# Cross-attention with residual, then a thresholded top-8 mixture of SiLU experts

A Trainium2 kernel in raw Bass, and a series of changes to it. Each change is traced through the code, then its result is given.

The first block carries four groups of 512 tokens through normalisation and attention, the first three of them also through output projection, and begins the routing. `pipeline` runs each step with a lead of 0, 1 or 2 groups: rounds -2 and -1 fill the pipe, a `Fori` makes two trips, and two rounds drain it. The tensor engine projects and transposes into the PSUM buffers `F2`, `M2` and `S4`, the scalar engine copies high parts and evaluates functions, the vector engine makes low parts, norms and softmax sums, and GpSimd handles `y_lo` and the scaling of `prob`; counting semaphores, some credited through `AHEAD`, order them. The weights land in `w_raw` by two loads (`s_wq`, `s_w`), have their Q and K columns centred (`s_centred`), are copied to `w_hi` and `wo_hi` (`s_w_hi`) and subtracted into `w_lo` and `wo_lo` (`s_w_lo`) by functions in `setup`, and later buffers share bytes with `w_raw`. The second block streams 24 chunks of expert weights per group and runs the last group's late steps between chunks.

## The inputs

The reference program's inputs, by name, type and shape:

~~~text
x: float32 [32, 64, 256]
ctx_1024: float32 [32, 64, 128]
L0_xattn_Wq: float32 [256, 256]
L0_xattn_bq: float32 [256]
L0_xattn_Wk: float32 [128, 256]
L0_xattn_bk: float32 [256]
L0_xattn_Wv: float32 [128, 256]
L0_xattn_bv: float32 [256]
L0_xattn_Wkv_dca: float32 [128, 512]
L0_xattn_bkv_dca: float32 [512]
L0_xattn_qn_w: float32 [16]
L0_xattn_qn_b: float32 [16]
L0_xattn_kn_w: float32 [16]
L0_xattn_kn_b: float32 [16]
L0_xattn_kn_dca_w: float32 [16]
L0_xattn_kn_dca_b: float32 [16]
L0_xattn_Wo: float32 [256, 256]
L0_xattn_bo: float32 [256]
L0_ffn_gate_weight: float32 [32, 256]
L0_ffn_gate_up_proj: float32 [32, 192, 256]
L0_ffn_down_proj: float32 [32, 256, 96]
L0_ffn_layer_alpha: float32 []
~~~

## The kernel

This version passes the check below. Parts that the changes do not touch are left out, as marked.

~~~python
import numpy as np
import concourse.bass as bass
from concourse import mybir
from concourse.bass import ds
F32 = mybir.dt.float32
F32R = mybir.dt.float32r
ALU = mybir.AluOpType
ACT = mybir.ActivationFunctionType
AX = mybir.AxisListType.X
P = 128
BATCH, SEQ, D = 32, 64, 256
TOKENS = BATCH * SEQ
CTX, DCA = 128, 16
MAIN = SEQ - DCA
HEADS, HD = 16, 16
HC = HEADS // 2
RT = 4
EXPERTS, INTER, TOP_K = 32, 96, 8
TAU = 0.05
LN_EPS, HEAD_EPS = 1e-5, 1e-6
GROUP = 512
GROUPS = TOKENS // GROUP
PAIRS = GROUP // P
KC = D // P
CHUNKS = EXPERTS * INTER // P
SLOTS = 3
CREDIT = 3
LAG = 2
ROUTER_AT = 5
AHEAD_SPLIT = 4
W_Q, B_Q, PART_K = 0, 512, 768
W_KM, W_KD, B_K, PART_V = 768, 1024, 1280, 1536
W_VM, W_VD, B_V, W_O, B_O, W_G, W_END = 1536, 1792, 2048, 2304, 2816, 3072, 3136
C_ID, C_ODD, C_ALL, C_KIND, C_END = 0, 128, 130, 258, 386
PAR_QW, PAR_QB, PAR_K, PAR_ALPHA, PAR_END = 0, 1, 2, 6, 7
def build(nc, x, yT, w_attn, consts, params, w_up, w_down, out, c_dram):
    place = [nc.sbuf_base + (-nc.sbuf_base) % 64]
    top = nc.sbuf_usable_end
    def at(cursor, name, shape, dt=F32):
        size = int(np.prod(shape[1:])) * 4
        t = nc.alloc_sbuf_tensor_at(name, shape, dt, offset=cursor[0])
        cursor[0] += size + (-size) % 32
        assert cursor[0] <= top, (name, cursor[0], top)
        return t
    x2_hi = at(place, "x2_hi", [P, KC, TOKENS], F32R)
    x2_lo = at(place, "x2_lo", [P, KC, TOKENS], F32R)
    x1 = at(place, "x1", [P, GROUPS * PAIRS, D])
# ... lines 48 to 63 left out
    a1 = [place[0]]
    w_hi = at(a1, "w_hi", [P, W_O], F32R)
    w_lo = at(a1, "w_lo", [P, W_O], F32R)
    ones_kind = at(a1, "ones_kind", [P, P], F32R)
    y_raw = at(a1, "y_raw", [P, TOKENS])
# ... lines 69 to 75 left out
    prob = [at(a1, f"prob{i}", [P, HEADS, SEQ]) for i in range(2)]
    w_raw = at(raw_at, "w_raw", [P, W_END])
    assert raw_at[0] <= a1[0]
    v_diag = at(a1, "v_diag", [P, 2 * PAIRS, HC, 2, HD])
# ... lines 80 to 89 left out
    kn = at(both, "kn", [P, PAIRS, D])
    wo_hi = at(both, "wo_hi", [P, W_END - W_O], F32R)
    wo_lo = at(both, "wo_lo", [P, W_END - W_O], F32R)
    ones_all = at(both, "ones_all", [P, P], F32R)
    par = at(both, "par", [P, PAR_END])
# ... lines 95 to 105 left out
    F2 = nc.alloc_psum_tensor("F2", [P, 2, 512], F32)
    M2 = nc.alloc_psum_tensor("M2", [P, 2, 512], F32)
    S4 = nc.alloc_psum_tensor("S4", [P, 4, 512], F32)
    CT = S4[0:EXPERTS, 3, :]
    LATE = S4[:, 2:4, :]
    LAST = GROUPS - 1
    PER = dict(
        x_in=16, var1=1, seed1=1, xn=4, xT=2, x_hi=2, x_lo=2, y_hi=2, y_lo=2, q=2, k=2,
        q_sq=2, k_sq=2, ssq=4, seed2=2, qn=2, kn=2, qT=2, kT=2, qT_sb=2, k_diag=2, v=4, v_diag=4,
        s=4, s_sub=4, s_exp=4, s_rcp=4, prob=4, pT=8, pT_sb=8, ctx=4, c_hi=2, c_lo=2, o=2, res=2, var2=1,
        seed3=1, xn2=4, x2T=2, x2_hi=2, x2_lo=2, logitT=1, logitT_sb=1, logit=1, l_sub=1, l_exp=1, kept=1, comb=1, keep=32,
        dve=0,
    )
    sems = {n: nc.alloc_semaphore(f"s_{n}") for n in PER}
    s_cT, s_c_sb, s_c_out = (nc.alloc_semaphore(n) for n in ("s_cT", "s_c_sb", "s_c_out"))
    s_const, s_y_raw, s_wq, s_w, s_centred, s_w_hi, s_w_lo, s_ones, s_zero_y, s_raw, s_ln, s_hold, s_late_ln, s_late_dve = (
        nc.alloc_semaphore(n) for n in
        ("s_const", "s_y_raw", "s_wq", "s_w", "s_centred", "s_w_hi", "s_w_lo", "s_ones", "s_zero_y", "s_raw", "s_ln",
         "s_hold", "s_late_ln", "s_late_dve"))
    DVE_LINKS = 27
    LN_PER = 4
    AHEAD = dict(v=1, s=1, s_sub=1, ctx=1, res=1, l_sub=1, qT=1, v_diag=1 + 1, prob=1, o=1 + 2, keep=1)
    def per_group(engine, g):
        def wait(name, n):
            assert n > 0 or n + AHEAD[name] > 0
            engine.wait_ge(sems[name], g * PER[name] + n + AHEAD.get(name, 0))
        return wait
    def splits(hi, lo):
        return ((hi, 0), (hi, 1), (lo, 0))
    def pipeline(engine, steps, *chains, setup={}, late=(), between={}):
        for g in (-2, -1):
            for step, lead in steps:
                if g + lead >= 0:
                    step(g + lead)
                    if g + lead == 0 and step in setup:
                        setup[step]()
        before = [c.n for c in chains]
        with engine.Fori(0, GROUPS - 2) as g:
            for c in chains:
                c.base = g * c.per_round
            for step, lead in steps:
                step(g + lead)
            for c, n in zip(chains, before):
                assert c.n - n == c.per_round, (c.n - n)
        for c, n in zip(chains, before):
            c.base, c.n = 0, n + (GROUPS - 2) * c.per_round
        for g in (GROUPS - 2, GROUPS - 1):
            for step, lead in steps:
                if g + lead < GROUPS and not (g == LAST and step in late):
                    step(g + lead)
                for further, group in between.get((g, step), ()):
                    further(group)
    class Chain:
# ... lines 159 to 164 left out
        def need(self, n):
            self.engine.wait_ge(self.sem, self.base + n)
# ... lines 167 to 173 left out
    def tensor_steps(pe, o_banks, x2_banks):
        T = nc.tensor
# ... lines 176 to 179 left out
        def project(dst_banks, bias, w_col, name):
            hi, lo = (wo_hi, wo_lo) if name == "o" else (w_hi, w_lo)
            for j in range(2):
                if name == "o":
# ... lines 184 to 192 left out
        def transposes(wait, name_in, per, src, dst, name_out, free=None):
            for c in range(KC):
                if free:
                    free(c)
                for p in range(PAIRS):
                    if c == 0 and p % per == 0:
                        wait(name_in, p // per + 1)
                    ins = T.transpose(dst[:, c, p * P:(p + 1) * P], src[:, p, c * P:(c + 1) * P], ident)
                ins.then_inc(sems[name_out], 1)
        wait_o = [None]
        def project_o(g):
            wait_o[0] = per_group(pe, g)
            wait_o[0]("s_sub", 4)
            project(o_banks, B_O - W_O, 0, "o")
        def x2_transposes(g):
            transposes(per_group(pe, g), "xn2", 1, kn, x2_banks, "x2T")
        def logits(g):
            wait = per_group(pe, g)
            wait("x2_lo", 2)
            for c in range(KC):
                w = slice(W_G - W_O + c * EXPERTS, W_G - W_O + (c + 1) * EXPERTS)
                ins = split_product(x2_banks[0:EXPERTS, 0, :], (wo_hi[:, w], wo_lo[:, w]),
                                    (f_hi[:, c, :], f_lo[:, c, :]), c == 0, c == KC - 1)
            ins.then_inc(sems["logitT"], 1)
        def logit_transposes(g):
            per_group(pe, g)("logitT_sb", 1)
            pe.sem_inc(s_hold, 1)
# ... lines 220 to 223 left out
        def combined_transposes(g):
            pe.wait_ge(sems["comb"], g + 1)
            if g:
                pe.wait_ge(s_c_sb, g)
            for p in range(PAIRS):
                ins = T.transpose(CT[:, p * P:(p + 1) * P], combined[:, g * PAIRS + p, :], ident)
            ins.then_inc(s_cT, 1)
        return (split_product, project, transposes), (project_o, x2_transposes, logits, logit_transposes, combined_transposes)
    def scalar_steps(act, lns, x2_banks):
        A = nc.scalar
        def seed(src, tmp, dst, scale, eps_col, name):
            lns.link(A.activation(tmp, src, ACT.Ln, scale=scale, bias=eps[:, eps_col:eps_col + 1]))
            A.activation(dst, tmp, ACT.Exp, scale=-0.5).then_inc(sems[name], 1)
        def seed3(g):
            wait = per_group(act, g)
            wait("var2", 1)
            seed(mv[:, 1, :, 1], ln[:, 1, :], rl[:, 1, :], 1.0, 0, "seed3")
        def x2_high(g):
            wait = per_group(act, g)
            for c in range(KC):
                wait("x2T", c + 1)
                A.activation(f_hi[:, c, :], x2_banks[:, c, :], ACT.Copy).then_inc(sems["x2_hi"], 1)
        def copy_logits(g):
            per_group(act, g)("logitT", 1)
            A.activation(experts_major, x2_banks[0:EXPERTS, 0, :], ACT.Copy).then_inc(sems["logitT_sb"], 1)
        def logit_exp(g):
            wait = per_group(act, g)
            wait("l_sub", 1)
            A.activation(rt[:, 0], rt[:, 0], ACT.Exp).then_inc(sems["l_exp"], 1)
        def copy_combined(g, dst):
            act.wait_ge(s_cT, g + 1)
            A.activation(dst, CT, ACT.Copy).then_inc(s_c_sb, 1)
        return seed, (seed3, x2_high, copy_logits, logit_exp), copy_combined
    def vector_steps(dve, chain, o_banks, x2_banks):
        V = nc.vector
# ... lines 259 to 277 left out
        def apply_norm(dst, g, i, wait, var_name, seed_name, out_name):
# ... lines 279 to 281 left out
            for p in range(PAIRS):
                V.tensor_scalar(dst[:, p, :], x1[:, ds(g * PAIRS + p, 1), :].rearrange("p a d -> p (a d)"),
                                mv[:, i, p, 0:1], rl[:, i, p:p + 1], ALU.subtract, ALU.mult)\
                    .then_inc(sems[out_name], 1)
        def residual(g):
            wait = per_group(dve, g)
            for j in range(2):
# ... lines 289 to 293 left out
            moments(g, 1, "var2")
        def norm2(g):
            apply_norm(kn, g, 1, per_group(dve, g), "var2", "seed3", "xn2")
        def x2_low(g):
            wait = per_group(dve, g)
            for c in range(KC):
# ... lines 300 to 302 left out
        L = x2_banks[:, 1, 0:PAIRS * EXPERTS].rearrange("p (a e) -> p a e", e=EXPERTS)
        wide = [P, PAIRS, EXPERTS]
        def col(i):
            return r1[:, i, :].unsqueeze(2).broadcast_to(wide)
        def router_max(g):
            wait = per_group(dve, g)
            wait("logit", 1)
# ... lines 310 to 313 left out
        alpha = par[:, PAR_ALPHA:PAR_ALPHA + 1]
        def router_keep(g):
            per_group(dve, g)("l_exp", 1)
            V.tensor_copy(combined[:, ds(g * PAIRS, PAIRS), :], rt[:, 0]).then_inc(sems["kept"], 1)
        def of_group(g):
            return combined[:, g * PAIRS:(g + 1) * PAIRS, :]
        def router_top(g):
# ... lines 321 to 337 left out
            V.tensor_scalar(active, weight, alpha, TAU, ALU.mult, ALU.is_ge)
            chain.need(in_top)
        def router_fallback(g):
            e = of_group(g)
            lk(V.tensor_reduce(r1[:, 2, :], scaled, axis=AX, op=ALU.max))
            in_top = chain.mark(V.tensor_tensor(is_max, scaled, r1[:, 2, :].unsqueeze(2)
                                                .broadcast_to([P, PAIRS, TOP_K]), ALU.is_equal))
            V.tensor_scalar(r1[:, 3, :], r1[:, 2, :], TAU, None, ALU.is_lt)
            chain.need(in_top)
            in_top = chain.mark(V.tensor_tensor(is_max, is_max, top, ALU.mult))
            V.scalar_tensor_tensor(active, marked, 0.0, active, ALU.is_lt, ALU.mult)
            chain.need(in_top)
            lk(V.tensor_reduce(candidate[:, :, 0:1], is_max, axis=AX, op=ALU.max))
            hold()
# ... lines 352 to 354 left out
        def router_weights(g):
# ... lines 356 to 361 left out
            V.tensor_tensor(of_group(g), active, col(4), ALU.mult).then_inc(sems["comb"], 1)
        return (newton, moments, apply_norm), (residual, norm2, x2_low, router_max, router_keep, router_top, router_fallback, router_weights)
    with nc.Block() as block:
        @block.sync
        def _(sp):
            for name, n in AHEAD.items():
                sp.sem_inc(sems[name], n)
            sp.dma_start(x1[:, 0:PAIRS, :], x[:, 0:PAIRS, :]).then_inc(sems["x_in"], 16)
            sp.dma_start(con[:], consts).then_inc(s_const, 16)
            sp.dma_start(par[:], params).then_inc(s_const, 16)
            sp.dma_start(y_raw[:], yT).then_inc(s_y_raw, 16)
            for g in range(1, GROUPS):
                sp.wait_ge(sems["x_in"], 16 * g)
                sp.dma_start(x1[:, g * PAIRS:(g + 1) * PAIRS, :], x[:, g * PAIRS:(g + 1) * PAIRS, :])\
                    .then_inc(sems["x_in"], 16)
            for i in range(4):
                n = CHUNKS // 4
                sp.dma_start(up_raw[:, i * n:(i + 1) * n], w_up[:, i * n:(i + 1) * n]).then_inc(s_raw, 16)
            with sp.Fori(0, LAST) as g:
                keep_x2(sp, g)
            sp.wait_ge(s_c_sb, 1)
            sp.dma_start(c_dram[:, 0:GROUP], c_first).then_inc(s_c_out, 16)
            sp.wait_ge(sems["keep"], 32 * LAST + AHEAD["keep"])
        kinds = ((0, MAIN), (MAIN, SEQ))
        @block.gpsimd
        def _(pool):
            G = nc.gpsimd
            G.memset(v_diag[:], 0.0)
            for t in (*y_hi, *y_lo):
                last = G.memset(t[:].bitcast(F32), 0.0)
            last.then_inc(s_zero_y, 1)
            pool.wait_ge(s_zero_y, 1)
            pool.wait_ge(s_y_raw, 16)
            def context_low(g):
                wait = per_group(pool, g)
                y = y_raw[:, ds(g * GROUP, GROUP)].rearrange("p (a b s) -> p a b s", b=2, s=SEQ)
                for i, (a, b) in enumerate(kinds):
                    wait("y_hi", i + 1)
                    for t, n in ((0, 2), (2, 1)):
                        ins = G.tensor_tensor(y_lo[i][:, :, t:t + n, a:b], y[:, :, 0:n, a:b],
                                              y_hi[i][:, :, t:t + n, a:b].bitcast(F32), ALU.subtract)
                    ins.then_inc(sems["y_lo"], 1)
            def normalise(p):
                def step(g):
                    wait = per_group(pool, g)
                    wait("s_rcp", p + 1)
                    for i, (a, b) in enumerate(kinds):
                        t = prob[p % 2][:, :, a:b]
                        ins = G.tensor_tensor(t, t, sm[:, p % 2, i, :].unsqueeze(2).broadcast_to([P, HEADS, b - a]),
                                              ALU.mult)
                    ins.then_inc(sems["prob"], 1)
                return step
            pipeline(pool, [(context_low, 1), (normalise(2), 0), (normalise(3), 0), (normalise(0), 1),
                            (normalise(1), 1)])
        @block.scalar
        def _(act):
            A = nc.scalar
            act.dma_start(w_raw[:, 0:PART_K], w_attn[:, 0:PART_K]).then_inc(s_wq, 16)
            act.dma_start(w_raw[:, PART_K:], w_attn[:, PART_K:]).then_inc(s_w, 16)
            A.preload_act_table_set("natural_log_exp_and_others")
            act.wait_ge(s_const, 32)
            A.activation(ones_all[:], con[:, C_ALL:C_ALL + P], ACT.Copy).then_inc(s_ones, 1)
            A.activation(ones_kind[:], con[:, C_KIND:C_KIND + P], ACT.Copy).then_inc(s_ones, 1)
            def raw_weights_read():
                act.wait_ge(s_w_lo, 4)
            def weights_high():
                act.wait_ge(s_centred, 1)
                A.activation(w_hi[:, 0:PART_K], w_raw[:, 0:PART_K], ACT.Copy).then_inc(s_w_hi, 1)
                act.wait_ge(s_centred, 2)
                A.activation(w_hi[:, PART_K:PART_V], w_raw[:, PART_K:PART_V], ACT.Copy).then_inc(s_w_hi, 1)
                A.activation(w_hi[:, PART_V:], w_raw[:, PART_V:W_O], ACT.Copy)
                A.activation(wo_hi[:], w_raw[:, W_O:], ACT.Copy).then_inc(s_w_hi, 1)
                act.wait_ge(s_y_raw, 16)
                act.wait_ge(s_zero_y, 1)
            lns = Chain(act, s_ln, 4)
            seed, late, copy_combined = scalar_steps(act, lns, M2)
            seed3, x2_high, copy_logits, logit_exp = late
            def context_high(g):
                wait = per_group(act, g)
                y = y_raw[:, ds(g * GROUP, GROUP)].rearrange("p (a b s) -> p a b s", b=2, s=SEQ)
                wait("v", 0)
                for i, (a, b) in enumerate(kinds):
                    for t, n in ((0, 2), (2, 1)):
                        ins = A.activation(y_hi[i][:, :, t:t + n, a:b], y[:, :, 0:n, a:b], ACT.Copy)
                    ins.then_inc(sems["y_hi"], 1)
            def seed1(g):
                wait = per_group(act, g)
                wait("var1", 1)
                seed(mv[:, 0, :, 1], ln[:, 0, :], rl[:, 0, :], 1.0, 0, "seed1")
            def x_high(g):
                wait = per_group(act, g)
                wait("o", -2)
                for c in range(KC):
                    wait("xT", c + 1)
                    A.activation(f_hi[:, c, :], F2[:, c, :], ACT.Copy).then_inc(sems["x_hi"], 1)
            def squares(i):
                def step(g):
                    wait = per_group(act, g)
                    name = "qk"[i]
                    for j in range(2):
                        wait(name, j + 1)
                        if i:
                            wait("ssq", j + 1)
                        A.activation(sq[j][:], F2[:, j, :], ACT.Square).then_inc(sems[name + "_sq"], 1)
                return step
            def seed2(i):
                def step(g):
                    wait = per_group(act, g)
                    wait("ssq", 2 * i + 2)
                    seed(ss[:, i, :], nw[:, 0, :], rs[:, i, :], 1.0 / HD, 1, "seed2")
                return step
# ... lines 473 to 489 left out
            def diagonal_v(p):
                def step(g):
                    wait = per_group(act, g)
                    wait("v", p + 1)
                    wait("ctx", 0)
                    v = F2[:, p % 2, :].rearrange("p (t h e d) -> p t h e d", t=2, e=2, d=HD)
                    A.activation(v_diag[0:SEQ, 2 * p:2 * p + 2, :, 0, :], v[0:SEQ, :, :, 0, :], ACT.Copy)
                    A.activation(v_diag[SEQ:P, 2 * p, :, 1, :], v[SEQ:P, 1, :, 1, :], ACT.Copy)
                    A.activation(v_diag[SEQ:P, 2 * p + 1, :, 1, :], v[SEQ:P, 0, :, 1, :], ACT.Copy).then_inc(sems["v_diag"], 1)
                return step
            def exps(p):
                def step(g):
                    wait = per_group(act, g)
                    wait("s_sub", p + 1)
                    t = prob[p % 2][:].rearrange("p h s -> p (h s)")
                    A.activation(t, t, ACT.Exp, scale=HD ** -0.5).then_inc(sems["s_exp"], 1)
                return step
            def copy_pT(p, j):
                def step(g):
                    wait = per_group(act, g)
                    wait("ctx", max(p - 1, 0))
                    wait("pT", 2 * p + j + 1)
                    A.activation(pT[p % 2][:, 4 * j:4 * j + 4, :].rearrange("p a b -> p (a b)"),
                                 M2[:, 0, :], ACT.Copy).then_inc(sems["pT_sb"], 1)
                return step
            def ctx_high(j):
                def step(g):
                    wait = per_group(act, g)
                    wait("ctx", 2 * j + 2)
                    wait("keep", 0)
                    A.activation(f_hi[:, :, j * 256:(j + 1) * 256].rearrange("p c (a t) -> p a c t", t=P),
                                 M2[:, 1, :].rearrange("p (a c t) -> p a c t", c=KC, t=P), ACT.Copy)\
                        .then_inc(sems["c_hi"], 1)
                return step
            pipeline(act, [
                (squares(0), 1), (copy_pT(0, 0), 0), (copy_pT(0, 1), 0), (seed2(0), 1), (copy_pT(1, 0), 0),
                (context_high, 1), (exps(2), 0), (copy_pT(1, 1), 0), (queries, 1), (ctx_high(0), 0),
                (exps(3), 0), (squares(1), 1), (copy_pT(2, 0), 0), (seed2(1), 1), (copy_pT(2, 1), 0),
                (copy_pT(3, 0), 0), (copy_pT(3, 1), 0), (ctx_high(1), 0), (seed1, 2), (keys, 1), (diagonal_v(0), 1), (diagonal_v(1), 1), (diagonal_v(2), 1), (diagonal_v(3), 1),
                (seed3, 0), (x_high, 2), (exps(0), 1), (x2_high, 0), (copy_logits, 0), (logit_exp, 0), (exps(1), 1)], lns, setup={x_high: weights_high, context_high: raw_weights_read}, late=late)
            copy_combined(0, c_first)
        @block.vector
        def _(dve):
            V = nc.vector
            chain = Chain(dve, sems["dve"], DVE_LINKS)
            lk = chain.link
            (newton, moments, apply_norm), late = vector_steps(dve, chain, S4, M2)
            residual, norm2, x2_low, router_max, router_keep, *router = late
            V.memset(r8[:, 4], -3.0)
            V.memset(eps[:, 0:1], LN_EPS)
            V.memset(eps[:, 1:2], HEAD_EPS)
            dve.wait_ge(s_zero_y, 1)
            def centre(a, b):
                n = (b - a) // HD
                v = w_raw[:, a:b].rearrange("p (h d) -> p h d", d=HD)
                mean = ss[:, 0, 0:n]
                lk(V.tensor_reduce(mean, v, axis=AX, op=ALU.add))
                lk(V.tensor_scalar(mean, mean, 1.0 / HD, None, ALU.mult))
                V.tensor_tensor(v, v, mean.unsqueeze(2).broadcast_to([P, n, HD]), ALU.subtract).then_inc(s_centred, 1)
            def weights_low(hi, lo, a, b, made, bias, base=0):
                dve.wait_ge(s_w_hi, made)
                t, c = slice(a - base, b - base), slice(bias - base, bias - base + D)
                lk(V.tensor_tensor(lo[:, t], w_raw[:, a:b], hi[:, t].bitcast(F32), ALU.subtract))
                for r in (32, 96):
                    ins = V.tensor_copy(hi[r:r + 1, c], lo[r:r + 1, c])
                ins.then_inc(s_w_lo, 1)
            def centre_queries():
                dve.wait_ge(s_wq, 16)
                centre(0, PART_K)
            def prepare_weights():
                weights_low(w_hi, w_lo, 0, PART_K, 1, B_Q)
                dve.wait_ge(s_const, 32)
                for e in range(2):
                    V.tensor_scalar(par_k[:, e, :], par[:, PAR_K:PAR_K + 4], con[:, C_ODD + e:C_ODD + e + 1], None,
                                    ALU.mult)
                dve.wait_ge(s_w, 16)
                dve.wait_ge(s_centred, 1)
                centre(PART_K, PART_V)
                weights_low(w_hi, w_lo, PART_K, PART_V, 2, B_K)
            def prepare_further_weights():
                weights_low(w_hi, w_lo, PART_V, W_O, 3, B_V)
                weights_low(wo_hi, wo_lo, W_O, W_END, 3, B_O, W_O)
            def norm1(g):
                wait = per_group(dve, g)
                wait("x_in", 16)
                moments(g, 0, "var1")
            def norm1_apply(g):
                wait = per_group(dve, g)
                wait("qT", 0)
                apply_norm(xn, g, 0, wait, "var1", "seed1", "xn")
            def x_low(c):
                def step(g):
                    wait = per_group(dve, g)
                    wait("x_hi", c + 1)
                    V.tensor_tensor(f_lo[:, c, :], F2[:, c, :], f_hi[:, c, :].bitcast(F32), ALU.subtract)\
                        .then_inc(sems["x_lo"], 1)
                return step
            def square_sums(i):
                def step(g):
                    wait = per_group(dve, g)
                    for j in range(2):
                        wait("qk"[i] + "_sq", j + 1)
                        V.tensor_reduce(ss[:, i, j * 32:(j + 1) * 32], sq[j][:].rearrange("p (h d) -> p h d", d=HD),
                                        axis=AX, op=ALU.add).then_inc(sems["ssq"], 1)
                return step
            def head_norm(i):
                dst, name = ((xn, "qn"), (kn, "kn"))[i]
                def step(g):
                    wait = per_group(dve, g)
                    wait("seed2", i + 1)
                    newton(ss[:, i, :], 1.0 / HD, HEAD_EPS, rs[:, i, :], PAIRS * HEADS)
                    for j in range(2):
                        V.tensor_tensor(dst[:, 2 * j:2 * j + 2, :].rearrange("p a (h d) -> p (a h) d", d=HD),
                                        F2[:, j, :].rearrange("p (h d) -> p h d", d=HD),
                                        rs[:, i, 32 * j:32 * j + 32].unsqueeze(2).broadcast_to([P, 32, HD]), ALU.mult)\
                            .then_inc(sems[name], 1)
                return step
            def keys_read(g):
                per_group(dve, g)("kT", 2)
            def subtract_max(p):
                def step(g):
                    wait = per_group(dve, g)
                    wait("s", p + 1)
                    wait("pT", 2 * (p - 1)) if p >= 2 else None
                    wait("s_sub", max(p - 1, 0))
                    S = S4[:, :, 0:256].rearrange("p r (h s) -> p r h s", s=SEQ)
                    four = prob[p % 2][:].rearrange("p (r h) s -> p r h s", r=RT)
                    for i, (a, b) in enumerate(kinds):
                        ins = V.tensor_reduce(mx[:, p % 2, i, :].rearrange("p (r h) -> p r h", r=RT), S[:, :, :, a:b],
                                              axis=AX, op=ALU.max)
                    lk(ins)
                    for i, (a, b) in enumerate(kinds):
                        m = mx[:, p % 2, i, :].rearrange("p (r h) -> p r h", r=RT).unsqueeze(3)
                        ins = V.tensor_tensor(four[:, :, :, a:b], S[:, :, :, a:b],
                                              m.broadcast_to([P, RT, HEADS // RT, b - a]), ALU.subtract)
                    ins.then_inc(sems["s_sub"], 1)
                return step
            def sums(p):
                def step(g):
                    wait = per_group(dve, g)
                    wait("s_exp", p + 1)
                    wait("prob", max(p - 1, 0))
                    for i, (a, b) in enumerate(kinds):
                        ins = V.tensor_reduce(sm[:, p % 2, i, :], prob[p % 2][:, :, a:b], axis=AX, op=ALU.add)
                    lk(ins)
                    V.reciprocal(sm[:, p % 2], sm[:, p % 2]).then_inc(sems["s_rcp"], 1)
                return step
            def ctx_low(j):
                def step(g):
                    wait = per_group(dve, g)
                    wait("c_hi", j + 1)
                    V.tensor_tensor(f_lo[:, :, j * 256:(j + 1) * 256].rearrange("p c (a t) -> p a c t", t=P),
                                    M2[:, 1, :].rearrange("p (a c t) -> p a c t", c=KC, t=P),
                                    f_hi[:, :, j * 256:(j + 1) * 256].bitcast(F32)
                                    .rearrange("p c (a t) -> p a c t", t=P),
                                    ALU.subtract).then_inc(sems["c_lo"], 1)
                return step
            x_low1, head_norm_q = x_low(1), head_norm(0)
            sums_3 = sums(3)
            between = {(LAST, sums_3): [(step, 0) for step in router]}
            pipeline(dve, [(square_sums(0), 1), (subtract_max(2), 0), (head_norm_q, 1), (subtract_max(3), 0), (sums(2), 0), (ctx_low(0), 0), (sums_3, 0), (square_sums(1), 1), (norm1, 2), (head_norm(1), 1), (ctx_low(1), 0), (norm1_apply, 2), (residual, 0), (x_low(0), 2), (keys_read, 1), (norm2, 0), (x_low1, 2), (subtract_max(0), 1), (sums(0), 1), (x2_low, 0), (subtract_max(1), 1), (router_max, 0), (router_keep, 0), (sums(1), 1)], chain, setup={norm1_apply: centre_queries, x_low1: prepare_weights,
                              head_norm_q: prepare_further_weights},
                late=late, between=between)
        @block.tensor
        def _(pe):
            T = nc.tensor
            pe.wait_ge(s_const, 32)
            (split_product, project, transposes), late = tensor_steps(pe, S4, M2)
            project_o, x2_transposes, logits, logit_transposes, combined_transposes = late
            def query_weights():
                pe.wait_ge(s_ones, 2)
                pe.wait_ge(s_w_lo, 1)
            def other_weights():
                pe.wait_ge(s_w_lo, 4)
            def x_transposes(g):
                wait = per_group(pe, g)
                transposes(wait, "xn", 1, xn, F2, "xT", lambda c: wait("v_diag", c - 1))
            def project_q(g):
                wait = per_group(pe, g)
                wait("x_lo", 2)
                project(F2, B_Q, W_Q, "q")
            def q_transposes(g):
                transposes(per_group(pe, g), "qn", 2, xn, F2, "qT")
            def context(dst, rows, bias, cols):
                T.matmul(dst, ones_kind[:], w_hi[:, bias:bias + D], start=True, stop=False)
                for i, w in enumerate(cols):
                    ins = split_product(dst, (rows(y_hi[i]), rows(y_lo[i])),
                                        (w_hi[:, w:w + D], w_lo[:, w:w + D]), False, i == 1)
                return ins
            def project_k(g):
                wait = per_group(pe, g)
                wait("y_lo", 2)
                for j in range(2):
                    wait("qT_sb", j + 1)
                    for p in (2 * j, 2 * j + 1):
                        ins = context(F2[:, j, (p % 2) * D:(p % 2 + 1) * D],
                                      lambda t: t[:, p, 0:2, :].rearrange("p a s -> p (a s)"), B_K, (W_KM, W_KD))
                    ins.then_inc(sems["k"], 1)
            def k_transposes(g):
                transposes(per_group(pe, g), "kn", 2, kn, F2, "kT")
            def project_v(p):
                def step(g):
                    wait = per_group(pe, g)
                    if p < 2:
                        wait("k_diag", p + 1)
                    else:
                        wait("v_diag", p - 1)
                    for b in range(2):
                        ins = context(F2[:, p % 2, b * D:(b + 1) * D],
                                      lambda t: t[:, p, b:b + 2, :].rearrange("p a s -> p (a s)"), B_V, (W_VM, W_VD))
                    ins.then_inc(sems["v"], 1)
                return step
# ... lines 702 to 720 left out
            def p_transposes(p, j):
                def step(g):
                    wait = per_group(pe, g)
                    if j == 0:
                        wait("prob", p + 1)
                    if p == 0 and j == 0:
                        wait("l_sub", 0)
                    else:
                        wait("pT_sb", 2 * p + j)
                    flat = prob[p % 2][:].rearrange("p h s -> p (h s)")
                    for i in range(4):
                        n = 4 * j + i
                        ins = T.transpose(M2[:, 0, i * P:(i + 1) * P], flat[:, n * P:(n + 1) * P], ident)
                    ins.then_inc(sems["pT"], 1)
                return step
            def attend(p):
                def step(g):
                    wait = per_group(pe, g)
                    if p == 0:
                        wait("v_diag", 4)
                    if p == 2:
                        wait("c_lo", 1)
                    wait("pT_sb", 2 * p + 2)
                    for b in range(2):
                        for n in range(HC):
                            r, c = n // KC, n % KC
                            col = ((p % 2) * KC + c) * P + b * SEQ
                            ins = T.matmul(M2[32 * r:32 * r + 32, 1, col:col + SEQ],
                                           v_diag[:, 2 * p + b, RT * c + r].rearrange("p e d -> p (e d)"),
                                           pT[p % 2][:, n, b * SEQ:(b + 1) * SEQ], start=True, stop=True)
                    ins.then_inc(sems["ctx"], 1)
                return step
            pipeline(pe, [
                (p_transposes(0, 0), 0), (scores(2), 0), (p_transposes(0, 1), 0), (p_transposes(1, 0), 0),
                (attend(0), 0), (p_transposes(1, 1), 0), (scores(3), 0), (q_transposes, 1), (attend(1), 0),
                (project_k, 1), (p_transposes(2, 0), 0), (p_transposes(2, 1), 0), (p_transposes(3, 0), 0),
                (attend(2), 0), (p_transposes(3, 1), 0), (attend(3), 0), (k_transposes, 1), (project_o, 0),
                (project_v(0), 1), (project_v(1), 1), (project_v(2), 1), (project_v(3), 1),
                (x_transposes, 2), (scores(0), 1), (project_q, 2), (x2_transposes, 0), (scores(1), 1),
                (logits, 0), (logit_transposes, 0)], setup={x_transposes: query_weights, q_transposes: other_weights}, late=late)
            pe.wait_ge(sems["s_sub"], 4 * GROUPS + AHEAD["s_sub"])
            combined_transposes(0)
    made = ("gate", "up", "silu", "scaled", "h", "h_hi", "h_lo", "down", "dn_hi", "dn_lo")
    ev = {n: nc.alloc_semaphore(f"e_{n}") for n in made}
    s_cb = [nc.alloc_semaphore(f"e_cb{i}") for i in range(SLOTS)]
    s_dn = [nc.alloc_semaphore(f"e_dn{i}") for i in range(SLOTS)]
    s_split, s_split_lo, s_acc_sb, s_yT, s_y, s_out = (nc.alloc_semaphore(f"e_{n}") for n in
                                                      ("split", "split_lo", "acc_sb", "yT", "y", "out"))
    G8 = [F2[:, 0, :], F2[:, 1, :]]
    U8 = [M2[:, 0, :], M2[:, 1, :]]
    ACC, YT = S4[:, 0:2, :], S4[:, 2:4, :]
    def waits(engine):
        def wait(name, g, j, back=0):
            engine.wait_ge(ev[name], g * CHUNKS + j + (1 + CREDIT - back))
        return wait
    with nc.Block() as block2:
        @block2.sync
        def _(sp):
            for sem in (s_acc_sb, s_yT, s_y, s_out):
                sp.sem_inc(sem, 1)
            def loads(g):
                sp.wait_ge(s_c_out, g * 16 + 16)
                sp.sem_inc(s_hold, 1)
                def triple(m):
                    for r in range(SLOTS):
                        c = g * CHUNKS + m * SLOTS + r
                        sp.wait_ge(ev["scaled"], c + (1 + CREDIT - SLOTS))
                        cut = (96, 64, 32)[r]
                        for e, a, b in ((r, 0, cut), (r + 1, cut, P)):
                            src = c_dram[ds(m * 4 + e, 1), ds(g * GROUP, GROUP)].broadcast_to([b - a, GROUP])
                            sp.dma_start(cb[r][a:b, :], src).then_inc(s_cb[r], 16)
                        sp.wait_ge(ev["dn_lo"], c + (1 + CREDIT - SLOTS))
                        sp.dma_start(dn_raw[r][:], w_down[ds(m * SLOTS + r, 1), :, :].rearrange("a p d -> (a p) d"))\
                            .then_inc(s_dn[r], 16)
                with sp.Fori(0, CHUNKS // SLOTS) as m:
                    triple(m)
            loads(0)
            with sp.Fori(1, GROUPS) as g:
                loads(g)
            sp.wait_ge(s_out, 16 * GROUPS + 1)
        def run(engine, body, finish, late={}):
            def chunks(g, first):
                for j in range(CHUNKS):
                    body(g, j, g * (CHUNKS // SLOTS) + (j // SLOTS + 1), first)
                    for step, group in (late.get(j, ()) if first else ()):
                        step(group)
                    if not first and j in (LAG - 1, LAG, LAG + 2):
                        finish(g - 1, j, False)
            chunks(0, True)
# ... lines 810 to 814 left out
        def _(pool):
            G = nc.gpsimd
            wait = waits(pool)
            for name in ("scaled", "dn_lo"):
                pool.sem_inc(ev[name], CREDIT)
            def body(g, j, fills, first):
                r = j % SLOTS
                wait("silu", g, j)
                pool.wait_ge(s_cb[r], fills * 32)
                G.tensor_tensor(hid[r][:], hid[r][:], cb[r][:], ALU.mult).then_inc(ev["scaled"], 1)
                wait("dn_hi", g, j)
                wait("down", g, j, SLOTS)
                G.tensor_tensor(dn_lo[r][:], dn_raw[r][:], dn_hi[r][:].bitcast(F32), ALU.subtract)\
                    .then_inc(ev["dn_lo"], 1)
            run(pool, body, lambda g, j, last: None)
        @block2.scalar
        def _(act):
            A = nc.scalar
            wait = waits(act)
            for name in ("silu", "h_hi", "dn_hi"):
                act.sem_inc(ev[name], CREDIT)
            act.wait_ge(s_raw, 64)
            def split_high(j):
                if j < CHUNKS:
                    A.activation(up_hi[:, j].rearrange("p k g f -> p (k g f)"),
                                 up_raw[:, j].rearrange("p k g f -> p (k g f)"), ACT.Copy).then_inc(s_split, 1)
            for j in range(AHEAD_SPLIT):
                split_high(j)
            _, (seed3, x2_high, copy_logits, logit_exp), copy_combined = scalar_steps(act, Chain(act, s_late_ln, 1), LATE)
            seed3(LAST)
            act.wait_ge(s_c_out, 16)
            A.preload_act_table_set("silu_and_others")
            def body(g, j, fills, first):
                r = j % SLOTS
                wait("down", g, j, SLOTS)
                act.wait_ge(s_dn[r], fills * 16)
                A.activation(dn_hi[r][:], dn_raw[r][:], ACT.Copy).then_inc(ev["dn_hi"], 1)
                wait("gate", g, j)
                wait("h_lo", g, j, SLOTS)
                A.activation(hid[r][:], G8[j % 2], ACT.Silu).then_inc(ev["silu"], 1)
                wait("h", g, j)
                wait("down", g, j, 2)
                A.activation(h_hi[j % 2][:], hid[r][:], ACT.Copy).then_inc(ev["h_hi"], 1)
                if first:
                    split_high(j + AHEAD_SPLIT)
            def finish(g, j, last):
                if j == LAG - 1:
                    wait("down", g, CHUNKS - 1)
                    act.wait_ge(s_yT, g * 2 + 1)
                    A.activation(acc_sb[:, 0, :], ACC[:, 0, :], ACT.Copy).then_inc(s_acc_sb, 1)
                if j == LAG + 2:
                    act.wait_ge(s_y, g * 2 + 3)
                    act.dma_start(out[:, ds(g * PAIRS, PAIRS), :], y_out[:]).then_inc(s_out, 16)
            def store_combined(g):
                if g > 1:
                    act.wait_ge(s_c_out, 16 * g)
                copy_combined(g, experts_major)
                act.wait_ge(s_c_sb, g + 1)
                act.dma_start(c_dram[:, g * GROUP:(g + 1) * GROUP], experts_major).then_inc(s_c_out, 16)
            steps = {2: [(x2_high, LAST)], 3: [(lambda g: keep_x2(act, g), LAST)], 4: [(copy_logits, LAST)], 7: [(logit_exp, LAST)]}
            for g in range(1, GROUPS):
                steps[ROUTER_AT + 6 * g] = [(store_combined, g)]
            run(act, body, finish, steps)
        @block2.vector
        def _(dve):
            V = nc.vector
# ... lines 881 to 926 left out
        def _(pe):
            T = nc.tensor
# ... lines 929 to 981 left out
def kernel(**inputs):
# ... lines 983 to 985 left out
    def rows(t, n):
        return t.reshape(n, P, -1).transpose(1, 0, 2).reshape(P, -1)
# ... lines 988 to 1007 left out
    for i, n in enumerate(("qn_w", "qn_b", "kn_w", "kn_b", "kn_dca_w", "kn_dca_b")):
        params[:, i] = np.tile(a[n], HC)
# ... lines 1010 to 1019 left out
    aps = {n: nc.dram_tensor(n, t.shape, F32, kind="ExternalInput").ap() for n, t in arrays.items()}
    out = nc.dram_tensor("out", (TOKENS, D), F32, kind="ExternalOutput").ap()
    c_dram = nc.dram_tensor("c_dram", (EXPERTS, TOKENS), F32, kind="Internal").ap()
# ... lines 1023 to 1027 left out
~~~

## The check

Each version is built for the chip and then run in the instruction-level simulator with its race detector on. The run must end, and the outputs must be finite and agree with the reference within bounds. A version can fail by a data race (a PSUM bank conflict among them), a semaphore race, a deadlock, NaN or inf, wrong values, a read of memory that it has not written, or a refusal by the build. The simulator fills memory that was never written with NaN and refuses most reads of bytes that still belong to an earlier tile.

## Change 1, to the kernel above

~~~diff
--- before.py
+++ after.py
@@ -137,7 +137,7 @@
             for step, lead in steps:
                 if g + lead >= 0:
                     step(g + lead)
-                    if g + lead == 0 and step in setup:
+                    if g == -2 and step in setup:
                         setup[step]()
         before = [c.n for c in chains]
         with engine.Fori(0, GROUPS - 2) as g:
@@ -422,15 +422,14 @@
             act.wait_ge(s_const, 32)
             A.activation(ones_all[:], con[:, C_ALL:C_ALL + P], ACT.Copy).then_inc(s_ones, 1)
             A.activation(ones_kind[:], con[:, C_KIND:C_KIND + P], ACT.Copy).then_inc(s_ones, 1)
-            def raw_weights_read():
-                act.wait_ge(s_w_lo, 4)
             def weights_high():
                 act.wait_ge(s_centred, 1)
                 A.activation(w_hi[:, 0:PART_K], w_raw[:, 0:PART_K], ACT.Copy).then_inc(s_w_hi, 1)
+                act.wait_ge(s_w, 16)
+                A.activation(w_hi[:, PART_V:], w_raw[:, PART_V:W_O], ACT.Copy)
+                A.activation(wo_hi[:], w_raw[:, W_O:], ACT.Copy).then_inc(s_w_hi, 1)
                 act.wait_ge(s_centred, 2)
                 A.activation(w_hi[:, PART_K:PART_V], w_raw[:, PART_K:PART_V], ACT.Copy).then_inc(s_w_hi, 1)
-                A.activation(w_hi[:, PART_V:], w_raw[:, PART_V:W_O], ACT.Copy)
-                A.activation(wo_hi[:], w_raw[:, W_O:], ACT.Copy).then_inc(s_w_hi, 1)
                 act.wait_ge(s_y_raw, 16)
                 act.wait_ge(s_zero_y, 1)
             lns = Chain(act, s_ln, 4)
@@ -526,7 +525,7 @@
                 (context_high, 1), (exps(2), 0), (copy_pT(1, 1), 0), (queries, 1), (ctx_high(0), 0),
                 (exps(3), 0), (squares(1), 1), (copy_pT(2, 0), 0), (seed2(1), 1), (copy_pT(2, 1), 0),
                 (copy_pT(3, 0), 0), (copy_pT(3, 1), 0), (ctx_high(1), 0), (seed1, 2), (keys, 1), (diagonal_v(0), 1), (diagonal_v(1), 1), (diagonal_v(2), 1), (diagonal_v(3), 1),
-                (seed3, 0), (x_high, 2), (exps(0), 1), (x2_high, 0), (copy_logits, 0), (logit_exp, 0), (exps(1), 1)], lns, setup={x_high: weights_high, context_high: raw_weights_read}, late=late)
+                (seed3, 0), (x_high, 2), (exps(0), 1), (x2_high, 0), (copy_logits, 0), (logit_exp, 0), (exps(1), 1)], lns, setup={x_high: weights_high}, late=late)
             copy_combined(0, c_first)
         @block.vector
         def _(dve):
@@ -565,10 +564,9 @@
                 dve.wait_ge(s_w, 16)
                 dve.wait_ge(s_centred, 1)
                 centre(PART_K, PART_V)
-                weights_low(w_hi, w_lo, PART_K, PART_V, 2, B_K)
-            def prepare_further_weights():
-                weights_low(w_hi, w_lo, PART_V, W_O, 3, B_V)
-                weights_low(wo_hi, wo_lo, W_O, W_END, 3, B_O, W_O)
+                weights_low(w_hi, w_lo, PART_V, W_O, 2, B_V)
+                weights_low(wo_hi, wo_lo, W_O, W_END, 2, B_O, W_O)
+                weights_low(w_hi, w_lo, PART_K, PART_V, 3, B_K)
             def norm1(g):
                 wait = per_group(dve, g)
                 wait("x_in", 16)
@@ -644,11 +642,10 @@
                                     .rearrange("p c (a t) -> p a c t", t=P),
                                     ALU.subtract).then_inc(sems["c_lo"], 1)
                 return step
-            x_low1, head_norm_q = x_low(1), head_norm(0)
+            x_low1 = x_low(1)
             sums_3 = sums(3)
             between = {(LAST, sums_3): [(step, 0) for step in router]}
-            pipeline(dve, [(square_sums(0), 1), (subtract_max(2), 0), (head_norm_q, 1), (subtract_max(3), 0), (sums(2), 0), (ctx_low(0), 0), (sums_3, 0), (square_sums(1), 1), (norm1, 2), (head_norm(1), 1), (ctx_low(1), 0), (norm1_apply, 2), (residual, 0), (x_low(0), 2), (keys_read, 1), (norm2, 0), (x_low1, 2), (subtract_max(0), 1), (sums(0), 1), (x2_low, 0), (subtract_max(1), 1), (router_max, 0), (router_keep, 0), (sums(1), 1)], chain, setup={norm1_apply: centre_queries, x_low1: prepare_weights,
-                              head_norm_q: prepare_further_weights},
+            pipeline(dve, [(square_sums(0), 1), (subtract_max(2), 0), (head_norm(0), 1), (subtract_max(3), 0), (sums(2), 0), (ctx_low(0), 0), (sums_3, 0), (square_sums(1), 1), (norm1, 2), (head_norm(1), 1), (ctx_low(1), 0), (norm1_apply, 2), (residual, 0), (x_low(0), 2), (keys_read, 1), (norm2, 0), (x_low1, 2), (subtract_max(0), 1), (sums(0), 1), (x2_low, 0), (subtract_max(1), 1), (router_max, 0), (router_keep, 0), (sums(1), 1)], chain, setup={norm1_apply: centre_queries, x_low1: prepare_weights},
                 late=late, between=between)
         @block.tensor
         def _(pe):
~~~

The change runs setup functions only in the round g == -2, drops raw_weights_read, splits the V and output weights before the K weights, and does all remaining low parts in prepare_weights. Two things are to be checked: whether scalar-engine writes to bytes shared with w_raw follow the last read in weights_low, and whether project_k, project_v and project_o read weights only after their s_w_lo increments.

In round -2 the vector engine runs `x_low1` for group 0 and then all of `prepare_weights`, so the last `w_raw` read is the subtract in `weights_low(w_hi, w_lo, PART_K, PART_V, 3, B_K)`. `square_sums(0)` follows in round -1 and lifts `ssq` to 2. The Trainium skill's page "PSUM — Partial Sum Buffer" gives VectorE a strict FIFO queue, so that count comes after every `w_raw` read. `seed2(0)` waits for it, ahead of `queries`, `keys` and `exps` on the scalar queue. In round -1 only `squares(0)` runs earlier on that queue; the kernel above, which passes, lets it write `sq` before or beside the same reads, so `sq` shares none of their bytes.

`q_transposes` has lead 1, so `other_weights` is never called. But `q_transposes` waits for `qn`, raised by `head_norm(0)` behind all four `s_w_lo` increments, and `project_k`, `project_v` and `project_o` stand behind it on the tensor queue. The `s_w_hi` counts fit too: V and output are complete at 2, K at 3, and `s_centred` reaches 2 before the vector engine awaits either.

Verdict: it passes the check.

Result: the version passed the check.

## Change 2, to the kernel above

~~~diff
--- before.py
+++ after.py
@@ -427,10 +427,11 @@
             def weights_high():
                 act.wait_ge(s_centred, 1)
                 A.activation(w_hi[:, 0:PART_K], w_raw[:, 0:PART_K], ACT.Copy).then_inc(s_w_hi, 1)
+                act.wait_ge(s_w, 16)
+                A.activation(w_hi[:, PART_V:], w_raw[:, PART_V:W_O], ACT.Copy)
+                A.activation(wo_hi[:], w_raw[:, W_O:], ACT.Copy).then_inc(s_w_hi, 1)
                 act.wait_ge(s_centred, 2)
                 A.activation(w_hi[:, PART_K:PART_V], w_raw[:, PART_K:PART_V], ACT.Copy).then_inc(s_w_hi, 1)
-                A.activation(w_hi[:, PART_V:], w_raw[:, PART_V:W_O], ACT.Copy)
-                A.activation(wo_hi[:], w_raw[:, W_O:], ACT.Copy).then_inc(s_w_hi, 1)
                 act.wait_ge(s_y_raw, 16)
                 act.wait_ge(s_zero_y, 1)
             lns = Chain(act, s_ln, 4)
@@ -565,10 +566,10 @@
                 dve.wait_ge(s_w, 16)
                 dve.wait_ge(s_centred, 1)
                 centre(PART_K, PART_V)
-                weights_low(w_hi, w_lo, PART_K, PART_V, 2, B_K)
             def prepare_further_weights():
-                weights_low(w_hi, w_lo, PART_V, W_O, 3, B_V)
-                weights_low(wo_hi, wo_lo, W_O, W_END, 3, B_O, W_O)
+                weights_low(w_hi, w_lo, PART_K, PART_V, 3, B_K)
+                weights_low(w_hi, w_lo, PART_V, W_O, 2, B_V)
+                weights_low(wo_hi, wo_lo, W_O, W_END, 2, B_O, W_O)
             def norm1(g):
                 wait = per_group(dve, g)
                 wait("x_in", 16)
~~~

The change copies the V and output weights into w_hi and wo_hi before the K weights, moves the K call of weights_low into prepare_further_weights, and renumbers the s_w_hi waits. Two things are to be checked: whether each s_w_hi count awaited covers the columns its weights_low call reads, and whether project_k reads the K columns only after their s_w_lo increment, with no cycle of waits.

`weights_high` raises `s_w_hi` to 1 after the Q columns, to 2 after the copy into `wo_hi` and to 3 after the K columns. The Q call of `weights_low` waits for 1, the K call for 3, the V and output calls for 2. The V copy has no increment of its own, but the `wo_hi` copy behind it on ScalarE's strict FIFO queue carries the 2. The bias columns patched in rows 32 and 96 lie inside the same column ranges, so each patch also follows its copy.

`s_w_lo` counts Q, K, V and output as 1 to 4. After `q_transposes` for group 0 the tensor engine runs `other_weights`, which waits for 4, and `project_k` stands behind it. `q_transposes` needs `qn` from `head_norm_q`, which precedes `prepare_further_weights` on the vector queue. That function needs `s_w_hi` at 3, given in round -2 once `centre(PART_K, PART_V)` has raised `s_centred` to 2. `raw_weights_read` comes behind both `weights_high` and the `seed2(0)` that `head_norm_q` awaits, so the waits form no circle, and its wait for 4 still holds `queries` and every later scalar write until the moved K read is done.

Verdict: it passes the check.

Result: the version passed the check.

## Change 3, on top of change 1

~~~diff
--- before.py
+++ after.py
@@ -425,11 +425,10 @@
             def weights_high():
                 act.wait_ge(s_centred, 1)
                 A.activation(w_hi[:, 0:PART_K], w_raw[:, 0:PART_K], ACT.Copy).then_inc(s_w_hi, 1)
-                act.wait_ge(s_w, 16)
+                act.wait_ge(s_centred, 2)
+                A.activation(w_hi[:, PART_K:PART_V], w_raw[:, PART_K:PART_V], ACT.Copy).then_inc(s_w_hi, 1)
                 A.activation(w_hi[:, PART_V:], w_raw[:, PART_V:W_O], ACT.Copy)
                 A.activation(wo_hi[:], w_raw[:, W_O:], ACT.Copy).then_inc(s_w_hi, 1)
-                act.wait_ge(s_centred, 2)
-                A.activation(w_hi[:, PART_K:PART_V], w_raw[:, PART_K:PART_V], ACT.Copy).then_inc(s_w_hi, 1)
                 act.wait_ge(s_y_raw, 16)
                 act.wait_ge(s_zero_y, 1)
             lns = Chain(act, s_ln, 4)
@@ -754,7 +753,7 @@
                 (attend(2), 0), (p_transposes(3, 1), 0), (attend(3), 0), (k_transposes, 1), (project_o, 0),
                 (project_v(0), 1), (project_v(1), 1), (project_v(2), 1), (project_v(3), 1),
                 (x_transposes, 2), (scores(0), 1), (project_q, 2), (x2_transposes, 0), (scores(1), 1),
-                (logits, 0), (logit_transposes, 0)], setup={x_transposes: query_weights, q_transposes: other_weights}, late=late)
+                (logits, 0), (logit_transposes, 0)], setup={x_transposes: query_weights, project_q: other_weights}, late=late)
             pe.wait_ge(sems["s_sub"], 4 * GROUPS + AHEAD["s_sub"])
             combined_transposes(0)
     made = ("gate", "up", "silu", "scaled", "h", "h_hi", "h_lo", "down", "dn_hi", "dn_lo")
~~~

The change puts the K copy in weights_high back ahead of the V and output copies, and moves the other_weights setup from q_transposes to project_q. Two things are to be checked: whether the s_w_hi counts awaited in prepare_weights cover the w_hi and wo_hi columns each weights_low call reads, and whether s_w_lo can reach 4 without work the tensor engine issues after other_weights.

`weights_high` now raises `s_w_hi` to 1 after the Q columns and to 2 after the K columns. The copy into `w_hi[:, PART_V:]` follows with no increment, and the copy into `wo_hi` raises the count to 3. In the version it starts from, `prepare_weights` calls `weights_low(w_hi, w_lo, PART_V, W_O, 2, B_V)` first after `centre(PART_K, PART_V)`. Its wait for 2 is met by the K copy, one scalar instruction ahead of the V copy. The subtract then reads `w_hi` columns 1536 to 2303 while the scalar engine may still be writing them, and no semaphore stands between the two: a data race. The output call also waits for 2 where `wo_hi` needs 3, a second fault that comes after the first. The K call waits for 3 and is covered.

`project_q` has lead 2, so `other_weights` runs in round -2 behind `project_q` for group 0 and waits for `s_w_lo` at 4. The four `weights_low` calls give 4. They follow `x_low1`, which rests on `x_hi` and so on `x_transposes`, already issued. That wait needs no later tensor work; the first place decides.

Verdict: it fails with a data race.

Result: the version failed with a data race.

~~~text
RaceCondition: Single-core race (core 0)
READ(w_hi_77) without proper synchronization with prior op WRITE(w_hi_77) which is Activation instruction #11, but this READ is only synchronized with Activation instructions through #10.
Prior Instruction I-294 : ACT Activation out=[dt.float32r@w_hi_77_set+1536:[[2304, 128], [1, 768]]] in=[dt.float32@w_raw_92_set+1536:[[3136, 128], [1, 768]], 0, 1, 0] func=ActivationFunctionType.Copy 
Current Instruction I-787 : DVE TensorTensor wait:S[s_w_hi]>=2 out=[dt.float32r@w_lo_78_set+1536:[[2304, 128], [1, 768]]] in=[dt.float32@w_raw_92_set+1536:[[3136, 128], [1, 768]], dt.float32@w_hi_77_set+1536:[[2304, 128], [1, 768]]] op=AluOpType.subtract  update:S[s_dve]++1
~~~
